# A change to a kernel

A Trainium2 kernel in Tile for eight cores. Each change is traced through the code before it is run; then its result is given, and at the end why.

## The inputs

From the reference program:

~~~python
kernel_name = 'mk_prb_d1_jaxref_r4_ecfbfb'
def setup_float32(seed: int=0):
    np.random.seed(seed)
    _w = jnp.asarray
    def _L0_attn_setup():
        import jax, jax.numpy as jnp
        import numpy as np
        DIM = 512
        HIDDEN = 704
        EPS = 1e-05
        key = jax.random.key(0)
        ks = jax.random.split(key, 8)
        B, T = (4, 512)
        x = jax.random.normal(ks[0], (B, T, DIM), dtype=jnp.float32)
        Wk = jax.random.normal(ks[1], (HIDDEN, DIM), dtype=jnp.float32) / np.sqrt(DIM)
        Wr = jax.random.normal(ks[2], (HIDDEN, DIM), dtype=jnp.float32) / np.sqrt(DIM)
        Wv = jax.random.normal(ks[3], (DIM, HIDDEN), dtype=jnp.float32) / np.sqrt(HIDDEN)
        time_mix_k = jnp.ones((DIM,), dtype=jnp.float32)
        time_mix_r = jnp.ones((DIM,), dtype=jnp.float32)
        time_decay = jax.random.uniform(ks[4], (HIDDEN,), dtype=jnp.float32, minval=-0.1, maxval=-0.01)
        ln_gamma = jnp.ones((DIM,), dtype=jnp.float32)
        ln_beta = jnp.zeros((DIM,), dtype=jnp.float32)
        return {'x': x, 'time_mix_k': time_mix_k, 'time_mix_r': time_mix_r, 'Wk': Wk, 'Wr': Wr, 'Wv': Wv, 'time_decay': time_decay, 'ln_gamma': ln_gamma, 'ln_beta': ln_beta}
    _L0_attn_in = _L0_attn_setup()
    def _L0_ffn_setup():
        import jax, jax.numpy as jnp
        import numpy as np
        key = jax.random.key(0)
        k1, k2, k3, k4, k5 = jax.random.split(key, 5)
        B, L, H, N = (2, 512, 512, 2048)
        x = jax.random.normal(k1, (B, L, H), dtype=jnp.float32)
        W0 = jax.random.normal(k2, (N, H), dtype=jnp.float32) * (1.0 / np.sqrt(H))
        bias0 = jax.random.normal(k3, (N,), dtype=jnp.float32) * 0.02
        W1 = jax.random.normal(k4, (H, N), dtype=jnp.float32) * (1.0 / np.sqrt(N))
        bias1 = jax.random.normal(k5, (H,), dtype=jnp.float32) * 0.02
        return {'x': x, 'W0': W0, 'bias0': bias0, 'W1': W1, 'bias1': bias1}
    _L0_ffn_in = _L0_ffn_setup()
    _d = {'L0_attn_x': _L0_attn_in['x'], 'L0_attn_time_mix_k': _L0_attn_in['time_mix_k'], 'L0_attn_time_mix_r': _L0_attn_in['time_mix_r'], 'L0_attn_Wk': _L0_attn_in['Wk'], 'L0_attn_Wr': _L0_attn_in['Wr'], 'L0_attn_Wv': _L0_attn_in['Wv'], 'L0_attn_time_decay': _L0_attn_in['time_decay'], 'L0_attn_ln_gamma': _L0_attn_in['ln_gamma'], 'L0_attn_ln_beta': _L0_attn_in['ln_beta'], 'L0_ffn_W0': _L0_ffn_in['W0'], 'L0_ffn_bias0': _L0_ffn_in['bias0'], 'L0_ffn_W1': _L0_ffn_in['W1'], 'L0_ffn_bias1': _L0_ffn_in['bias1']}
    _x0 = _d['L0_attn_x']
    _d['L0_attn_x'] = jax.random.normal(jax.random.fold_in(jax.random.key(0), 1), (4, 1024, 512), dtype=_x0.dtype)
    del _x0
    return _d
def setup_inputs():
    return {k: jnp.asarray(v).astype(jnp.bfloat16) for k, v in setup_float32(0).items()}
~~~

## The kernel

This version passes the check below.

~~~python
import math
from concourse import mybir
import concourse.bass as bass
from concourse.libnrt import (
    PhysicalAddress,
    get_dma_mask_from_physical,
    logical_to_physical_core_id,
)
F32 = mybir.dt.float32
BF = mybir.dt.bfloat16
AF = mybir.ActivationFunctionType
ALU = mybir.AluOpType
POOL = mybir.EngineType.Pool
SP = mybir.EngineType.SP
EPS = 1e-5
ARMS = 256
QUAD = ("core_b", "hbm")
def input_shard_spec():
    return {
        "L0_attn_x": (("core_a", "core_b"), "hbm", None),
        "L0_ffn_W0": (QUAD, None),
        "L0_ffn_bias0": (QUAD,),
        "L0_ffn_W1": (None, QUAD),
        "L0_attn_Wk": (None, QUAD),
        "L0_attn_Wr": (None, QUAD),
        "L0_attn_Wv": (QUAD, None),
    }
def route(arm, src_rank, dst_rank):
    base = arm.logical - arm.logical % 8
    dst = logical_to_physical_core_id(base + dst_rank, arm.node_id_4)
    src = logical_to_physical_core_id(base + src_rank, arm.node_id_4)
    pa = PhysicalAddress.from_phys(dst, node_id=arm.node_id_4)
    return dict(pid=pa.pnc, routing_id=pa.rid, dma_engine_mask=get_dma_mask_from_physical(src, dst))
def width(arm, src_rank, dst_rank):
    return bin(route(arm, src_rank, dst_rank)["dma_engine_mask"]).count("1")
def parts(arm, src_rank, dst_ranks, dsts, srcs, sems):
    ways = [route(arm, src_rank, d) for d in dst_ranks]
    mask = 0xFFFF
    for w in ways:
        mask &= w["dma_engine_mask"]
    bits = [b for b in range(16) if mask >> b & 1]
    n = len(ways)
    cut = [len(bits) * i // n for i in range(n + 1)]
    return [
        bass.RemoteDMATransfer(
            dma_engine_mask=sum(1 << b for b in bits[cut[i] : cut[i + 1]]),
            srcs=[srcs[i]],
            dsts=[bass.Dst(dsts[i], rid=w["routing_id"], pnc=w["pid"], write_sem=sems[i].sem)],
        )
        for i, w in enumerate(ways)
    ]
def kernel(tc, ins, outs):
    with tc.manual_schedule():
        body(tc, ins, outs)
def body(tc, ins, outs):
    nc = tc.nc
    out = outs[0]
    x = ins["L0_attn_x"]
    Wk, Wr, Wv = ins["L0_attn_Wk"], ins["L0_attn_Wr"], ins["L0_attn_Wv"]
    W0, W1 = ins["L0_ffn_W0"], ins["L0_ffn_W1"]
    o = out.rearrange("b t c -> (b t) c").rearrange("(r a p) c -> r p a c", r=8, p=128)
    G = [list(range(8))]
    HJ = [128] * 5 + [64]
    STORES = [(0, 0, 128, 0, 512, 2), (1, 0, 128, 0, 512, 2), (2, 0, 128, 0, 256, 1), (2, 0, 128, 256, 512, 1)]
    STORES += [(3, t, t + 64, c, c + 256, 1) for c in (0, 256) for t in (0, 64)]
    GRP = [[(0, 8)]] * 7 + [[(0, 4), (4, 8)]]
    V, S_, T, P = nc.vector, nc.scalar, nc.tensor, nc.gpsimd
    with (
        tc.sbuf_pool(name="sb", bufs=1) as sb,
        tc.sbuf_pool(name="wk", bufs=4) as wk,
        tc.psum_pool(name="pm", bufs=5) as pm,
        tc.psum_pool(name="pt", bufs=3) as pt,
    ):
        def new(shape, dt, name):
            return sb.tile(shape, dt, name=name)
        xt = new([128, 4, 512], BF, "xt")
        prm, b00 = new([128, 128], BF, "prm"), new([128, 4], F32, "b00")
        w0s = new([128, 4, 512], BF, "w0s")
        wks, wrs = new([128, 6, 128], BF, "wks"), new([128, 6, 128], BF, "wrs")
        w1s, wvs = new([128, 4, 512], BF, "w1s"), new([128, 768], BF, "wvs")
        bc = new([128, 3, 512], BF, "bc")
        idn, warm = new([128, 128], BF, "idn"), new([128, 512], BF, "warm")
        nhalf, zst = new([128, 4], F32, "nhalf"), new([128, 4], F32, "zst")
        sout, sin = [new([128, 4], F32, f"sout{g}") for g in range(2)], [new([128, 4], F32, f"sin{g}") for g in range(2)]
        mv, rs, sd, eps = new([128, 4, 2], F32, "mv"), new([128, 4], F32, "rs"), new([128, 4], F32, "sd"), new([128, 1], F32, "eps")
        xn = new([128, 4, 512], BF, "xn")
        pc, wd, ee = new([128, 32], F32, "pc"), new([128, 6], F32, "wd"), new([128, 6], F32, "ee")
        w0T = [new([128, 2052], BF, f"w0T{d}") for d in range(4)]
        w1T = [new([128, 2048], BF, f"w1T{d}") for d in range(4)]
        wkT, wrT, wvT = new([128, 2880], BF, "wkT"), new([128, 2880], BF, "wrT"), new([128, 3072], BF, "wvT")
        wko, wro, wvo = new([128, 704], BF, "wko"), new([128, 704], BF, "wro"), new([128, 768], BF, "wvo")
        xT, xs = new([128, 4, 512], BF, "xT"), new([128, 4, 512], BF, "xs")
        xk, xr = new([128, 4, 512], BF, "xk"), new([128, 4, 512], BF, "xr")
        edge, halo = new([128, 2, 4], BF, "edge"), new([128, 4], BF, "halo")
        land = new([128, 4, 8, 512], BF, "land")
        DT = new([128, 16, 512], BF, "DT")
        rk, S, rr, A = (new([128, 6, 512], BF, n) for n in ("rk", "S", "rr", "A"))
        bb, xb = new([128, 512], BF, "bb"), new([128, 4, 512], BF, "xb")
        xv = x[0].rearrange("(a p) c -> p a c", p=128)
        w0v = W0[:, :].rearrange("(a p) c -> p a c", p=128)
        for a in range(2):
            nc.sync.dma_start(out=xt[:, a, :], in_=xv[:, a, :])
        for n in range(4):
            nc.sync.dma_start(out=w0s[:, n, :], in_=w0v[:, n, :])
        for a in range(2, 4):
            nc.sync.dma_start(out=xt[:, a, :], in_=xv[:, a, :])
        V.memset(eps[:], EPS)
        V.memset(nhalf[:], -0.5)
        V.memset(warm[:], 0.0)
        tiny = wk.tile([128, 1], F32, name="tiny")
        S_.activation(tiny[:], eps[:], AF.Sqrt)
        P.memset(prm[:], 0.0)
        P.memset(idn[:], 0.0)
        P.affine_select(out=idn[:], in_=idn[:], pattern=[[-1, 128]], compare_op=ALU.not_equal, fill=1.0, base=0, channel_multiplier=1)
        P.memset(wvs[:, 704:768], 0.0)
        for t in (wks, wrs):
            P.memset(t[64:128, 5, :], 0.0)
        td = ins["L0_attn_time_decay"]
        def load_kr(s, w):
            nc.sync.dma_start(out=s[:, 0:5, :], in_=w[0:640, :].rearrange("(a p) c -> p a c", p=128))
            nc.sync.dma_start(out=s[0:64, 5, :], in_=w[640:704, :])
        nc.sync.dma_start(out=w0T[0][:, 2048:2052], in_=ins["L0_ffn_bias0"][:].rearrange("(a p) -> p a", p=128))
        load_kr(wks, Wk)
        load_kr(wrs, Wr)
        nc.sync.dma_start(out=prm[0:4, :], in_=ins["L0_attn_time_mix_k"][:].rearrange("(a p) -> a p", p=128))
        nc.sync.dma_start(out=prm[4:8, :], in_=ins["L0_attn_time_mix_r"][:].rearrange("(a p) -> a p", p=128))
        nc.sync.dma_start(out=prm[8:13, :], in_=td[0:640].rearrange("(a p) -> a p", p=128))
        nc.sync.dma_start(out=prm[13:14, 0:64], in_=td[640:704].rearrange("(a p) -> a p", p=64))
        nc.sync.dma_start(out=wvs[:, 0:704], in_=Wv[:, :])
        P.memset(zst[:], 0.0)
        for g in range(2):
            P.memset(sout[g][:], 0.0)
        P.memset(xs[:, :, 0:1], 0.0)
        P.memset(A[:, 5, :], 0.0)
        P.memset(ee[:], math.e)
        pw = pm.tile([128, 512], F32, name="mm")
        for _ in range(6):
            T.matmul(pw[:], lhsT=warm[:, 0:128], rhs=warm[:], start=True, stop=True)
        shared = [halo[:], land[:], wkT[:], wrT[:], wvT[:]] + [t[:] for t in sin + w0T[1:] + w1T[1:]]
        with tc.collective(replica_groups=G, shared_outs=shared, sems=9 + sum(q[1] > 1 for g in GRP for q in g)) as cc_:
            s_k, s_st0, s_st1, s_r, s_v, s_w1, s_loc, s_w0, s_w023 = cc_.sems[0:9]
            s_state = [s_st0, s_st1]
            free = list(cc_.sems[9:])
            s_out = [[free.pop() if q[1] > 1 else None for q in g] for g in GRP]
            def quad(r, d):
                return r - r % 4 + (r + d) % 4
            def spread(arm, dst, src, sem):
                r = arm.logical % 8
                ds = (1, 2, 3, 0)
                n = src.shape[1]
                cc_.remote_dma_fused(parts(arm, r, [quad(r, d) for d in ds], [dst[:, r % 4 * n : r % 4 * n + n]] * 4, [src[:]] * 4, [sem] * 4), local_sem=s_loc)
            def rotate(arm, tiles, d, sem):
                r = arm.logical % 8
                cc_.remote_dma(tiles[d][:], tiles[0][:], remote_sem=sem, local_sem=s_loc, **route(arm, r, quad(r, d)))
            sts = {}
            def stats(a):
                sts[a] = wk.tile([128, 6], F32, name="st")
                V.bn_stats(sts[a][:], xt[:, a, :])
            def aggr(a):
                V.bn_aggr(mv[:, a, :], sts[a][:])
            def std(a):
                S_.activation(sd[:, a : a + 1], mv[:, a, 1:2], AF.Sqrt, bias=eps[:])
            def rstd(a):
                V.reciprocal(rs[:, a : a + 1], sd[:, a : a + 1])
            def normalize(a):
                V.tensor_scalar(xn[:, a, :], xt[:, a, :], mv[:, a, 0:1], rs[:, a : a + 1], ALU.subtract, ALU.mult)
            def xn_transposes(pp, a):
                for c in range(4):
                    T.transpose(pp[:, c, :], xn[:, a, c * 128 : c * 128 + 128], idn[:])
            def kr_transposes(pp, s, js):
                for j in js:
                    T.transpose(pp[:, j * 128 : j * 128 + 128], s[:, j, :], idn[:])
            w0v = w0T[0][:, 0:2048].rearrange("p (n c k) -> p n c k", c=4, n=4)
            pw0 = []
            def w0_transposes(n):
                pw0.append(pt.tile([128, 4, 128], BF, name="pt"))
                for c in range(4):
                    T.transpose(pw0[n][:, c, :], w0s[:, n, c * 128 : c * 128 + 128], idn[:])
            def w0_copy(n):
                S_.copy(w0v[:, n, :, :], pw0[n][:])
            stats(0)
            aggr(0)
            std(0)
            stats(1)
            rstd(0)
            aggr(1)
            for n in range(3):
                w0_transposes(n)
            w0_copy(0)
            std(1)
            normalize(0)
            rstd(1)
            normalize(1)
            w0_copy(1)
            px = [pm.tile([128, 4, 128], BF, name="mm") for _ in range(2)]
            xn_transposes(px[0], 0)
            V.tensor_copy(xT[:, :, 0:128], px[0][:])
            w0_copy(2)
            w0_transposes(3)
            w0_copy(3)
            stats(2)
            aggr(2)
            xn_transposes(px[1], 1)
            S_.copy(xT[:, :, 128:256], px[1][:])
            for arm in tc.SwitchCoreId([POOL], n=ARMS):
                rotate(arm, w0T, 1, s_w0)
            std(2)
            stats(3)
            rstd(2)
            aggr(3)
            std(3)
            normalize(2)
            S_.copy(b00[:], w0T[0][:, 2048:2052])
            rstd(3)
            def gelu(d, i, p, b0):
                S_.activation(DT[:, d * 4 + i, :], p[:], AF.Gelu, bias=b0[:, i : i + 1])
            def ffn1_mm(d, i, p, h0, h1):
                for c in range(4):
                    T.matmul(p[:, h0:h1], lhsT=w0T[d][:, i * 512 + c * 128 : i * 512 + c * 128 + 128], rhs=xT[:, c, h0:h1], start=c == 0, stop=c == 3)
            def w1_transposes(h):
                pp = pt.tile([128, 1024], BF, name="pt")
                for i in range(2):
                    for c in range(4):
                        n = 2 * h + i
                        T.transpose(pp[:, i * 512 + c * 128 : i * 512 + c * 128 + 128], w1s[:, c, n * 128 : n * 128 + 128], idn[:])
                S_.copy(w1T[0][:, h * 1024 : h * 1024 + 1024], pp[:])
            ps = [pm.tile([128, 512], F32, name="mm") for _ in range(4)]
            def first(a, i):
                ffn1_mm(0, i, ps[i], a * 128, a * 128 + 128)
            for a in range(2):
                for i in range(4):
                    first(a, i)
            px2 = pm.tile([128, 4, 128], BF, name="mm")
            pk = pt.tile([128, 1024], BF, name="pt")
            kr_transposes(pk, wks, range(3))
            xn_transposes(px2, 2)
            kr_transposes(pk, wks, range(3, 6))
            normalize(3)
            V.tensor_copy(xT[:, :, 256:384], px2[:])
            V.tensor_copy(wko[:], pk[:, 0:704])
            pr = pt.tile([128, 1024], BF, name="pt")
            kr_transposes(pr, wrs, range(6))
            S_.copy(wro[:], pr[:, 0:704])
            px3 = pt.tile([128, 4, 128], BF, name="pt")
            first(2, 0)
            first(2, 1)
            xn_transposes(px3, 3)
            V.tensor_copy(xT[:, :, 384:512], px3[:])
            V.tensor_copy(edge[:, 1, :], xT[:, :, 1])
            V.tensor_copy(edge[:, 0, :], xT[:, :, 511])
            first(2, 2)
            first(2, 3)
            for i in range(4):
                first(3, i)
                gelu(0, i, ps[i], b00)
            pv = pt.tile([128, 1024], BF, name="pt")
            for j in range(6):
                T.transpose(pv[:, j * 128 : j * 128 + 128], wvs[:, j * 128 : j * 128 + 128], idn[:])
            T.transpose(pv[:, 768:896], prm[:], idn[:])
            V.tensor_copy(pc[:], pv[:, 768:800])
            S_.copy(wvo[:], pv[:, 0:768])
            for arm in tc.SwitchCoreId([POOL], n=ARMS):
                spread(arm, wkT, wko, s_k)
            P.memset(w1s[:, :, 0:1], 0.0)
            P.memset(bc[:, :, 0:1], 0.0)
            nc.sync.dma_start(out=w1s[:], in_=W1[:, :].rearrange("(a p) c -> p a c", p=128))
            for i, n in enumerate(("L0_attn_ln_gamma", "L0_attn_ln_beta", "L0_ffn_bias1")):
                nc.sync.dma_start(out=bc[:, i, :], in_=ins[n][:].rearrange("(o c) -> o c", o=1).to_broadcast([128, 512]))
            for arm in tc.SwitchCoreId([POOL], n=ARMS):
                r = arm.logical % 8
                if r % 2 == 0:
                    cc_.remote_dma_fused(parts(arm, r, [r + 1, r, r, r], [halo[:], halo[:], sin[0][:], sin[1][:]], [edge[:, 0, :], edge[:, 1, :], zst[:], zst[:]], [s_k, s_k, s_st0, s_st1]), local_sem=s_loc)
            cc_.wait_inc(s_w0, 16, acquire=[w0T[1][:]])
            cc_.wait_inc(s_k, 20, acquire=[wkT[:], halo[:]])
            P.tensor_tensor(out=wd[:], in0=ee[:], in1=pc[:, 8:14], op=ALU.pow)
            P.tensor_scalar(wd[:], wd[:], -1.0, None, ALU.mult)
            P.tensor_tensor(out=wd[:], in0=ee[:], in1=wd[:], op=ALU.pow)
            for arm in tc.SwitchCoreId([POOL], n=ARMS):
                spread(arm, wrT, wro, s_r)
                rotate(arm, w0T, 2, s_w023)
                rotate(arm, w0T, 3, s_w023)
                spread(arm, wvT, wvo, s_v)
            cc_.wait_inc(s_r, 16, acquire=[wrT[:]])
            cc_.wait_inc(s_w023, 32, acquire=[w0T[2][:], w0T[3][:]])
            def ffn1(d):
                b0 = wk.tile([128, 4], F32, name="b0")
                S_.copy(b0[:], w0T[d][:, 2048:2052])
                for i in range(4):
                    p = pm.tile([128, 512], F32, name="mm")
                    ffn1_mm(d, i, p, 0, 512)
                    gelu(d, i, p, b0)
            ffn1(1)
            w1_transposes(0)
            w1_transposes(1)
            def mix(t, off):
                for c in range(4):
                    V.scalar_tensor_tensor(out=t[:, c, :], in0=xs[:, c, :], scalar=pc[:, off + c : off + c + 1], in1=xT[:, c, :], op0=ALU.mult, op1=ALU.add)
            d0 = wk.tile([128, 4], F32, name="d0")
            def fix(t, off):
                d1 = wk.tile([128, 4], F32, name="d1")
                V.tensor_tensor(out=d1[:], in0=d0[:], in1=pc[:, off : off + 4], op=ALU.mult)
                V.tensor_tensor(out=t[:, :, 0], in0=d1[:], in1=xT[:, :, 0], op=ALU.add)
            for h in range(2):
                l, u = max(h * 256, 1), h * 256 + 256
                V.tensor_tensor(out=xs[:, :, l:u], in0=xT[:, :, l - 1 : u - 1], in1=xT[:, :, l:u], op=ALU.subtract)
            mix(xk, 0)
            V.tensor_tensor(out=d0[:], in0=halo[:], in1=xT[:, :, 0], op=ALU.subtract)
            fix(xk, 0)
            mix(xr, 4)
            fix(xr, 4)
            def kr_mm(p, w, j, n, src, c):
                T.matmul(p, lhsT=w[:, c * 704 + j * 128 : c * 704 + j * 128 + n], rhs=src[:, c, :], start=c == 0, stop=c == 3)
            def project(w, src, fin):
                for j in range(5):
                    p = pm.tile([128, 512], F32, name="mm")
                    for c in range(4):
                        kr_mm(p[:], w, j, 128, src, c)
                    fin(j, p)
            project(wkT, xk, lambda j, p: S_.activation(rk[:, j, :], p[:], AF.Relu))
            p = pm.tile([128, 512], F32, name="mm")
            for c in range(4):
                kr_mm(p[0:64], wkT, 5, 64, xk, c)
                kr_mm(p[64:128], wrT, 5, 64, xr, c)
            S_.activation(rk[0:64, 5, :], p[0:64], AF.Relu)
            S_.copy(rr[0:64, 5, :], p[64:128])
            for g in range(2):
                cc_.wait_inc(s_state[g], 4, acquire=[sin[g][:]])
                for j in range(3 * g, 3 * g + 3):
                    hj = HJ[j]
                    V.tensor_tensor_scan(S[0:hj, j, :], wd[0:hj, j : j + 1].to_broadcast([hj, 512]), rk[0:hj, j, :], sin[g][0:hj, j - 3 * g : j - 3 * g + 1], ALU.mult, ALU.add)
                if g == 0:
                    V.tensor_copy(sout[g][:, 0:3], S[:, 0:3, 511])
                else:
                    V.tensor_copy(sout[g][:, 0:2], S[:, 3:5, 511])
                    V.tensor_copy(sout[g][0:64, 2:3], S[0:64, 5:6, 511])
                for arm in tc.SwitchCoreId([POOL], n=ARMS):
                    r = arm.logical % 8
                    if r % 2 == 0:
                        cc_.remote_dma_fused(parts(arm, r, [r + 1] * 4, [sin[g][:]] * 4, [sout[g][:]] * 4, [s_state[g]] * 4)[:1], local_sem=s_loc)
            for arm in tc.SwitchCoreId([POOL], n=ARMS):
                for d in range(1, 4):
                    rotate(arm, w1T, d, s_w1)
            project(wrT, xr, lambda j, p: S_.copy(rr[:, j, :], p[:]))
            for j, hj in enumerate(HJ):
                V.tensor_tensor(out=A[0:hj, j, :], in0=S[0:hj, j, :], in1=rr[0:hj, j, :], op=ALU.mult)
            P.tensor_tensor(out=bb[:], in0=bc[:, 1, :], in1=bc[:, 2, :], op=ALU.add)
            for a in range(4):
                P.tensor_tensor(out=xb[:, a, :], in0=xt[:, a, :], in1=bb[:], op=ALU.add)
            ffn1(2)
            ffn1(3)
            cc_.wait_inc(s_v, 16, acquire=[wvT[:]])
            cc_.wait_inc(s_w1, 48, acquire=[t[:] for t in w1T[1:]])
            wv4 = wvT[:].rearrange("p (a c) -> p a c", a=4)
            zs = {}
            def att(a):
                p = pt.tile([128, 4, 128], F32, name="pt")
                for j in range(6):
                    T.matmul(p[:], lhsT=A[:, j, a * 128 : a * 128 + 128], rhs=wv4[:, :, j * 128 : j * 128 + 128], start=j == 0, stop=j == 5)
                pf = p[:].rearrange("p a c -> p (a c)")
                st = wk.tile([128, 6], F32, name="st")
                m2 = wk.tile([128, 2], F32, name="m2")
                ve = wk.tile([128, 1], F32, name="ve")
                rs2 = wk.tile([128, 1], F32, name="rs2")
                V.bn_stats(st[:], pf)
                V.bn_aggr(m2[:], st[:])
                V.tensor_scalar(ve[:], m2[:, 1:2], EPS, None, ALU.add)
                P.tensor_tensor(out=rs2[:], in0=ve[:], in1=nhalf[:, 0:1], op=ALU.pow)
                def rest():
                    z = wk.tile([128, 512], BF, name="z")
                    V.tensor_scalar(z[:], pf, m2[:, 0:1], rs2[:], ALU.subtract, ALU.mult)
                    V.tensor_tensor(out=z[:], in0=z[:], in1=bc[:, 0, :], op=ALU.mult)
                    V.tensor_tensor(out=z[:], in0=z[:], in1=xb[:, a, :], op=ALU.add)
                    zs[a] = z
                return rest
            def ffn2(a, t0, t1, c0, c1):
                p = pm.tile([128, 512], F32, name="mm")
                m = (t1 - t0) * (c1 - c0) // 128
                parts = [(o, c0 + o // 64 * m) for o in range(0, 128, t1 - t0)]
                for n in range(16):
                    for o, c in parts:
                        T.matmul(p[o : o + t1 - t0, 0:m], lhsT=DT[:, n, a * 128 + t0 : a * 128 + t1], rhs=w1T[n // 4][:, n % 4 * 512 + c : n % 4 * 512 + c + m], start=n == 0, stop=n == 15)
                for o, c in parts:
                    V.tensor_tensor(out=land[t0:t1, a, 0, c : c + m], in0=p[o : o + t1 - t0, 0:m], in1=zs[a][t0:t1, c : c + m], op=ALU.add)
                return land[t0:t1, a, 0, c0:c1]
            def output(k, then=None):
                a, t0, t1, c0, c1, n = STORES[k]
                w = (c1 - c0) // n
                u0, u1 = (48 if t0 else 0), (48 if t1 < 128 else 128)
                for i in range(n):
                    e0, e1 = c0 + i * w, c0 + i * w + w
                    y = ffn2(a, t0, t1, e0, e1)
                    if i == 0 and then:
                        then()
                    end = i == n - 1
                    for arm in tc.SwitchCoreId([POOL, SP] if end else [POOL], n=ARMS):
                        r = arm.logical % 8
                        if r:
                            sem = s_out[k][[q0 <= r < q1 for q0, q1 in GRP[k]].index(True)]
                            cc_.remote_dma(land[t0:t1, a, r, e0:e1], y, remote_sem=sem, local_sem=s_loc, **route(arm, r, 0))
                        elif end:
                            for g, (q0, q1) in enumerate(GRP[k]):
                                if q1 > 1:
                                    cc_.wait_inc(s_out[k][g], n * sum(width(arm, q, 0) for q in range(q0, q1) if q), acquire=[land[t0:t1, a, max(q0, 1) : q1, c0:c1]])
                                nc.sync.dma_start(out=o[q0:q1, u0:u1, a, c0:c1].rearrange("r p c -> p r c"), in_=land[u0:u1, a, q0:q1, c0:c1])
                        if end and k == len(STORES) - 1:
                            sent = sum(c[-1] for c in STORES) * width(arm, r, 0) if r else 0
                            cc_.wait_inc(s_loc, (144 if r % 2 else 168) + sent, block_collective=True)
            rest = att(0)
            then = att(1)
            rest()
            for k in range(len(STORES)):
                output(k, then)
                then = att(k + 2) if k < 2 else None
~~~

## The check

Each version is built for the chip and then run in the instruction-level simulator with its race detector on. The run must end, and the outputs must be finite and agree with the reference within bounds. A version can fail by a data race, a semaphore race, a deadlock, NaN or inf, wrong values, a read of memory that it has not written, or a refusal by the build. The simulator fills memory that was never written with NaN and refuses most reads of bytes that still belong to an earlier tile. Tile gives a tile its slot at its first write; tiles of one tag take their slots in the order in which the code first writes them, while other ready work may be reordered; a deadlock over slots is found when the kernel is built. The race detector takes semaphore waits and drains, with what follows from them, as order. Queue order serves between TensorE's matmuls and transposes, except in the row-tile case below; on another engine it does not order a compute instruction's write after an earlier compute instruction's read, whatever the distance. It also counts as data races, when nothing orders them, two engines on one PSUM bank and 32-partition quadrant, reads included; two matmuls from different row tiles of one tiling mode into one bank and quadrant; and two Pool instructions in which different Q7 cores both read or both write the same 16 partitions, the cores being counted from each operand's start partition. A wait on an engine's compute instruction covers its earlier compute instructions. Most reads of SBUF or PSUM bytes last written under another tensor's name are refused, padding included.

## Change 1, to the kernel above

~~~diff
--- before.py
+++ after.py
@@ -63,7 +63,7 @@
     HJ = [128] * 5 + [64]
     STORES = [(0, 0, 128, 0, 512, 2), (1, 0, 128, 0, 512, 2), (2, 0, 128, 0, 256, 1), (2, 0, 128, 256, 512, 1)]
     STORES += [(3, t, t + 64, c, c + 256, 1) for c in (0, 256) for t in (0, 64)]
-    GRP = [[(0, 8)]] * 7 + [[(0, 4), (4, 8)]]
+    GRP = [[(0, 8)]] * 2 + [[(0, 4), (4, 8)]] * 2 + [[(0, 8)]] * 3 + [[(0, 4), (4, 8)]]
     V, S_, T, P = nc.vector, nc.scalar, nc.tensor, nc.gpsimd
     with (
         tc.sbuf_pool(name="sb", bufs=1) as sb,
@@ -77,7 +77,7 @@
         prm, b00 = new([128, 128], BF, "prm"), new([128, 4], F32, "b00")
         w0s = new([128, 4, 512], BF, "w0s")
         wks, wrs = new([128, 6, 128], BF, "wks"), new([128, 6, 128], BF, "wrs")
-        w1s, wvs = new([128, 4, 512], BF, "w1s"), new([128, 768], BF, "wvs")
+        w1s, wvs = new([128, 16, 128], BF, "w1s"), new([128, 768], BF, "wvs")
         bc = new([128, 3, 512], BF, "bc")
         idn, warm = new([128, 128], BF, "idn"), new([128, 512], BF, "warm")
         nhalf, zst = new([128, 4], F32, "nhalf"), new([128, 4], F32, "zst")
@@ -97,11 +97,11 @@
         rk, S, rr, A = (new([128, 6, 512], BF, n) for n in ("rk", "S", "rr", "A"))
         bb, xb = new([128, 512], BF, "bb"), new([128, 4, 512], BF, "xb")
         xv = x[0].rearrange("(a p) c -> p a c", p=128)
-        w0v = W0[:, :].rearrange("(a p) c -> p a c", p=128)
+        w0v = W0[:, :].rearrange("(p a) c -> a p c", a=4)
         for a in range(2):
             nc.sync.dma_start(out=xt[:, a, :], in_=xv[:, a, :])
         for n in range(4):
-            nc.sync.dma_start(out=w0s[:, n, :], in_=w0v[:, n, :])
+            nc.sync.dma_start(out=w0s[:, n, :], in_=w0v[n])
         for a in range(2, 4):
             nc.sync.dma_start(out=xt[:, a, :], in_=xv[:, a, :])
         V.memset(eps[:], EPS)
@@ -119,7 +119,7 @@
         def load_kr(s, w):
             nc.sync.dma_start(out=s[:, 0:5, :], in_=w[0:640, :].rearrange("(a p) c -> p a c", p=128))
             nc.sync.dma_start(out=s[0:64, 5, :], in_=w[640:704, :])
-        nc.sync.dma_start(out=w0T[0][:, 2048:2052], in_=ins["L0_ffn_bias0"][:].rearrange("(a p) -> p a", p=128))
+        nc.sync.dma_start(out=w0T[0][:, 2048:2052], in_=ins["L0_ffn_bias0"][:].rearrange("(p a) -> p a", a=4))
         load_kr(wks, Wk)
         load_kr(wrs, Wr)
         nc.sync.dma_start(out=prm[0:4, :], in_=ins["L0_attn_time_mix_k"][:].rearrange("(a p) -> a p", p=128))
@@ -217,13 +217,6 @@
             def ffn1_mm(d, i, p, h0, h1):
                 for c in range(4):
                     T.matmul(p[:, h0:h1], lhsT=w0T[d][:, i * 512 + c * 128 : i * 512 + c * 128 + 128], rhs=xT[:, c, h0:h1], start=c == 0, stop=c == 3)
-            def w1_transposes(h):
-                pp = pt.tile([128, 1024], BF, name="pt")
-                for i in range(2):
-                    for c in range(4):
-                        n = 2 * h + i
-                        T.transpose(pp[:, i * 512 + c * 128 : i * 512 + c * 128 + 128], w1s[:, c, n * 128 : n * 128 + 128], idn[:])
-                S_.copy(w1T[0][:, h * 1024 : h * 1024 + 1024], pp[:])
             ps = [pm.tile([128, 512], F32, name="mm") for _ in range(4)]
             def first(a, i):
                 ffn1_mm(0, i, ps[i], a * 128, a * 128 + 128)
@@ -257,13 +250,13 @@
             for j in range(6):
                 T.transpose(pv[:, j * 128 : j * 128 + 128], wvs[:, j * 128 : j * 128 + 128], idn[:])
             T.transpose(pv[:, 768:896], prm[:], idn[:])
-            V.tensor_copy(pc[:], pv[:, 768:800])
             S_.copy(wvo[:], pv[:, 0:768])
             for arm in tc.SwitchCoreId([POOL], n=ARMS):
                 spread(arm, wkT, wko, s_k)
             P.memset(w1s[:, :, 0:1], 0.0)
             P.memset(bc[:, :, 0:1], 0.0)
-            nc.sync.dma_start(out=w1s[:], in_=W1[:, :].rearrange("(a p) c -> p a c", p=128))
+            for g in range(4):
+                nc.sync.dma_start(out=w1s[32 * g : 32 * g + 32], in_=W1[:, g * 128 : g * 128 + 128].rearrange("(b j) k -> j b k", j=32))
             for i, n in enumerate(("L0_attn_ln_gamma", "L0_attn_ln_beta", "L0_ffn_bias1")):
                 nc.sync.dma_start(out=bc[:, i, :], in_=ins[n][:].rearrange("(o c) -> o c", o=1).to_broadcast([128, 512]))
             for arm in tc.SwitchCoreId([POOL], n=ARMS):
@@ -290,8 +283,6 @@
                     ffn1_mm(d, i, p, 0, 512)
                     gelu(d, i, p, b0)
             ffn1(1)
-            w1_transposes(0)
-            w1_transposes(1)
             def mix(t, off):
                 for c in range(4):
                     V.scalar_tensor_tensor(out=t[:, c, :], in0=xs[:, c, :], scalar=pc[:, off + c : off + c + 1], in1=xT[:, c, :], op0=ALU.mult, op1=ALU.add)
@@ -303,9 +294,11 @@
             for h in range(2):
                 l, u = max(h * 256, 1), h * 256 + 256
                 V.tensor_tensor(out=xs[:, :, l:u], in0=xT[:, :, l - 1 : u - 1], in1=xT[:, :, l:u], op=ALU.subtract)
+            V.tensor_copy(pc[:], pv[:, 768:800])
             mix(xk, 0)
             V.tensor_tensor(out=d0[:], in0=halo[:], in1=xT[:, :, 0], op=ALU.subtract)
             fix(xk, 0)
+            V.transpose(out=w1T[0][:].rearrange("p (a b j) -> p b a j", a=4, b=16), in_=w1s[:].rearrange("p b (i a) -> p b a i", a=4))
             mix(xr, 4)
             fix(xr, 4)
             def kr_mm(p, w, j, n, src, c):
~~~

### Trace

1. The hunks in order.
- `GRP`: stores 2 and 3 get two groups, (0, 4) and (4, 8); touches `s_out`, the semaphore count and the final waits.
- `w1s`: from [128, 4, 512] to [128, 16, 128] BF, tag `w1s`.
- `w0v`: rows of W0 are now split `(p a)`, indexed `w0v[n]`.
- bias0: loaded as `(p a) -> p a`.
- `w1_transposes` is deleted, with its two `pt` tiles, its TensorE transposes and its ScalarE copies.
- `V.tensor_copy(pc[:], pv[:, 768:800])` leaves the place after the `prm` transpose; W1 is loaded by four DMAs of 32 partitions each.
- The two `w1_transposes` calls after `ffn1(1)` go.
- The `pc` copy reappears before `mix(xk, 0)`; a `V.transpose` from `w1s` to `w1T[0]` is added after `fix(xk, 0)`.

2. `GRP` and semaphores. The count is `9 + sum(q[1] > 1 ...)`. Before it was 9 + 7 + 2 = 18; now it is 9 + 2 + 4 + 3 + 2 = 20. `free` holds 11 and each group pops one, so the list empties exactly. For k = 2, n = 1: rank 1 gives `[True, False].index(True)` = 0, rank 5 gives 1. Rank 0 waits group 0 for the widths of q = 1..3 and acquires `land[0:128, 2, 1:4, 0:256]`; group 1 waits the widths of q = 4..7 and acquires `4:8`. Each semaphore has its own senders and full count. The store for group 0 includes row 0, which is `y`, written locally by VectorE. The final `s_loc` total uses `STORES`, unchanged, and the number of remote sends is unchanged. That part closes.

3. `w1s` space. 4 × 512 and 16 × 128 are both 2048 elements, 4096 bytes per partition. No growth. `P.memset(w1s[:, :, 0:1], 0.0)` now clears 16 elements per partition rather than 4, and the DMAs write over them afterwards; Tile tracks that write after write.

4. Does the new hidden-unit order agree on both sides of FFN? With `(p a)`, a = 4, `w0s[p, n, :]` holds W0 row 4p + n. After the transposes and `w0_copy(n)`, output column k of block n is hidden unit 4k + n. So `DT[p, d * 4 + n, :]` is unit 4p + n of shard d. Bias `b00[p, n]` is bias0[4p + n]. These match. The four W0 loads each still write [128, 512] from 512-element contiguous rows.

5. W1 layout. The local W1 is [512, 512]. DMA g writes `w1s[32g + j, b, k]` = W1[32b + j, 128g + k], with shapes [32, 16, 128] on both sides and 256-byte runs. The view `p b (i a) -> p b a i` gives input element (32g + j, b, a, i) = W1[32b + j, 128g + 4i + a]. The Trainium skill's VectorE page says the VectorE transpose works in independent 32×32 blocks, not across the whole 128. For trip b = 0, a = 0 the block is j by i; transposed, partition 32g + i gets, at inner position j, W1[32b + j, 128g + 4i + a]. The output view `p (a b j) -> p b a j` places it at column a·512 + b·32 + j. With p = 32g + i, 128g + 4i + a = 4p + a, and 32b + j is the output channel c. So `w1T[0][p, a * 512 + c]` = W1[c, 4p + a]. Middle, b = 7, a = 2: column 1024 + 224 + j, unit 4p + 2. Last, b = 15, a = 3: column 1536 + 480 + 31 = 2047. `ffn2` reads `w1T[n // 4][:, n % 4 * 512 + c ...]` against `DT[:, n, ...]`, unit 4p + n % 4. Values agree.

6. Legality of the transpose. Both operands are BF in SBUF, [128, 16, 4, 32], with partitions from dim 0; the input's inner step is 4 elements, the output's 1. One input only, so no quadrant question between two inputs. The Trainium skill does not say whether the transpose takes a 4-D strided pattern; that stays a small build risk.

7. Order of `w1T[0]`. Its only writer is now VectorE, before the `rotate(arm, w1T, d, s_w1)` arms on POOL. The rotations come later in the code, so the dependency is write then read, as `ffn2` also has. `w1T[0]` is not in `shared`; only `w1T[1:]` is.

8. `pt` slots. Three buffers. In code order the `pt` tiles from the end are pr, px3, pv, then formerly two for `w1_transposes`, and now the three or more of `att`. pv is read by the `wvo` copy on ScalarE and by the delayed `pc` copy on VectorE. `att(0)` takes the slot of pr or a later free one, long after both reads; no cycle through these slots. ScalarE and VectorE both read pv's bank, but Tile serializes same-bank pairs.

9. The moved `pc` copy: who reads `pc` between the old place and the new? `pc` is `new([128, 32], F32, "pc")`, and its only writer is `V.tensor_copy(pc[:], pv[:, 768:800])`. Readers are `mix` and `fix` (columns 0 to 7), after the new place, and
`P.tensor_tensor(out=wd[:], in0=ee[:], in1=pc[:, 8:14], op=ALU.pow)`.
This last line stands after `cc_.wait_inc(s_k, 20, ...)` and before `spread(arm, wrT, wro, s_r)`, so before `ffn1(1)`. The new copy stands after `ffn1(1)`, after the `xs` loop. No hunk touches the `wd` lines.

10. Could the scheduler or a dependency put the copy first anyway? Dependencies follow the order of the code: at the `wd` line no write of `pc` has been traced, so no read-after-write edge exists; the later copy gets a write-after-read edge on the Pool read, which forces the copy behind it. `P` also goes on to the spreads of `wrT`, whose arrival is waited on afterwards; with the edge above, nothing lets the Pool read slip behind the copy. No memset of `pc` exists elsewhere; `prm` is cleared, `ee` is set, `pc` is not. The read is therefore always of bytes that nobody has written. Tile gives a slot at the first write, so `pc` does not even have its slot at this read.

11. What follows if the read were allowed: the bytes are NaN, `wd` becomes NaN, `V.tensor_tensor_scan` carries it into `S`, `A` and the output. The read itself comes before any of that.

12. Weighing. Group splits, layouts and the transpose's index algebra agree. The certain fault on every schedule is the Pool read of `pc[:, 8:14]` ahead of its only write. A read of never-written memory is met first; NaN further on would be its consequence, and a refusal at build or over the slot is a lesser possibility. The forecast is a failure by reading unwritten memory.

Verdict before the run: it reads memory that it has not written, or goes out of bounds (chance of passing: 3 in 100).

### Result

The version read memory that it had not written, or went out of bounds.

~~~text
concourse.bass_interp.WorkerFailure: Worker process crashed during simulation: 1 (exit code 1), 8 (exit code 1)
Worker 1 raised RuntimeError: Attempt to read data for sbuf tensor pc_130 (id: 28) accessed memory that's uninitialized
(The other workers' errors are in this exception's `raised`, and on stderr.)
~~~

## Trying a fix

Steps 9 and 10 found it: tensor `pc_130` in Worker 1's message is `pc`, read as `pc[:, 8:14]` by Pool for `wd`. The only write must precede that read; its former place, directly after the `prm` transpose, also precedes `mix` and `fix`.

~~~diff
--- before.py
+++ after.py
@@ -251,4 +251,5 @@
                 T.transpose(pv[:, j * 128 : j * 128 + 128], wvs[:, j * 128 : j * 128 + 128], idn[:])
             T.transpose(pv[:, 768:896], prm[:], idn[:])
+            V.tensor_copy(pc[:], pv[:, 768:800])
             S_.copy(wvo[:], pv[:, 0:768])
             for arm in tc.SwitchCoreId([POOL], n=ARMS):
@@ -295,5 +296,4 @@
                 l, u = max(h * 256, 1), h * 256 + 256
                 V.tensor_tensor(out=xs[:, :, l:u], in0=xT[:, :, l - 1 : u - 1], in1=xT[:, :, l:u], op=ALU.subtract)
-            V.tensor_copy(pc[:], pv[:, 768:800])
             mix(xk, 0)
             V.tensor_tensor(out=d0[:], in0=halo[:], in1=xT[:, :, 0], op=ALU.subtract)
~~~

The copy again precedes every reader of `pc`, so the Pool read gains a true dependency. No tile, count or space changes, and the `pv` slot is freed no later. What remains is what the first fault may have hidden: the strided VectorE transpose in its block semantics, and the waits on the 20 semaphores. The index algebra and group counts close, so a pass is likely. Chance of passing: 86 in 100.

The patched version passed the check.

The pass confirms that the early copy gives the `wd` read its data, and that the W1 layout, the `V.transpose` and the new groups hold together in the check; none was tested alone, and the patched version was not run on a chip. The patch cures the fault. It gives up only the copy's later place on VectorE, behind the `xs` loop. A place just before the `wd` lines would also put the write first.

## Why change 1 failed

Dependencies follow the order in which the code states the accesses. That comes from Tile's tracking of them: with no earlier write there is nothing for a read to wait on. Before the change, the copy after the `prm` transpose protected the `wd` line. A chip would be harmed: `wd` would be computed from whatever those SBUF bytes held, and the scan's decay would be wrong. Not run there.

The trace in hindsight. The forecast was right, by the real cause. Step 9 decided it, by listing the readers of `pc` and finding the `wd` line above the only write; step 10's dependency argument closed the escape through reordering.

The doubt in step 6, whether the strided `V.transpose` is legal, is settled for the build and the simulator: the patched version keeps that line and passes. It also keeps the new layouts, the 20 semaphores and the split groups that steps 2 to 5 found sound.

To carry over. When a change moves a tile's only write later, list every reader of that tile on all engines, here Pool as well as VectorE, and check that each still stands after the write in the code.
